# Spilled xt chunks: stores issued from the Pool queue, reload before the last layer split in two, and a few post-step places shifted

A Trainium2 kernel in raw Bass, reviewed for correctness before it was run.

## The reference

~~~python
import numpy as np
import jax
import jax.numpy as jnp
def _softmax(x, axis=-1):
    return jax.nn.softmax(x, axis=axis)
def _gelu(x):
    return jax.nn.gelu(x, approximate=True)
def _silu(x):
    return jax.nn.silu(x)
def _sigmoid(x):
    return jax.nn.sigmoid(x)
def _layernorm(x, axis=-1, eps=1e-05):
    m = jnp.mean(x, axis=axis, keepdims=True)
    v = jnp.var(x, axis=axis, keepdims=True)
    return (x - m) / jnp.sqrt(v + eps)
def _scatter_add(tgt, idx, src, axis=0):
    return tgt.at[idx].add(src)
def _segment_sum(src, seg, n):
    return jax.ops.segment_sum(src, seg, n)
kernel_name = 'mk_adj_resnorm_d4_adj_r2_2f38fe'
def setup_inputs(seed: int=0):
    np.random.seed(seed)
    _w = jnp.asarray
    def _rec_inputs():
        import jax
        import jax.numpy as jnp
        _gk = jax.random.key(seed)
        x = -0.0005207 + 1.001 * jax.random.normal(jax.random.fold_in(_gk, 1), (4096, 128), jnp.float32)
        _w = (1.0 + jnp.arange(4096, dtype=jnp.float32)) ** (-0.5)
        _w = _w / _w.mean()
        _pij = jnp.clip(0.00195312 * _w[:, None] * _w[None, :], 0.0, 1.0)
        _a = jax.random.uniform(jax.random.fold_in(_gk, 2), (4096, 4096)) < _pij
        _a = jnp.logical_or(_a, jnp.eye(4096, dtype=bool))
        _af = _a.astype(jnp.float32)
        _af = _af * jax.random.uniform(jax.random.fold_in(_gk, 3), (4096, 4096), jnp.float32, 0.05, 1)
        adj = _af
        return (x, adj)
    x, adj = _rec_inputs()
    def _L0_gnn_setup():
        import jax, jax.numpy as jnp
        import numpy as np
        N, DIM = (8192, 128)
        def _gru_cell(x, h, W_ih, W_hh, b_ih, b_hh):
            gi = x @ W_ih.T + b_ih
            gh = h @ W_hh.T + b_hh
            i_r, i_z, i_n = jnp.split(gi, 3, axis=-1)
            h_r, h_z, h_n = jnp.split(gh, 3, axis=-1)
            r = jax.nn.sigmoid(i_r + h_r)
            z = jax.nn.sigmoid(i_z + h_z)
            n = jnp.tanh(i_n + r * h_n)
            return (1.0 - z) * n + z * h
        key = jax.random.key(seed)
        ks = jax.random.split(key, 8)
        states = jax.random.normal(ks[0], (N, DIM), dtype=jnp.float32)
        adj = jax.random.uniform(ks[1], (N, N), dtype=jnp.float32)
        s = 1.0 / np.sqrt(DIM)
        W_msg = jax.random.uniform(ks[2], (DIM, DIM), minval=-s, maxval=s, dtype=jnp.float32)
        b_msg = jax.random.uniform(ks[3], (DIM,), minval=-s, maxval=s, dtype=jnp.float32)
        W_ih = jax.random.uniform(ks[4], (3 * DIM, DIM), minval=-s, maxval=s, dtype=jnp.float32)
        W_hh = jax.random.uniform(ks[5], (3 * DIM, DIM), minval=-s, maxval=s, dtype=jnp.float32)
        b_ih = jax.random.uniform(ks[6], (3 * DIM,), minval=-s, maxval=s, dtype=jnp.float32)
        b_hh = jax.random.uniform(ks[7], (3 * DIM,), minval=-s, maxval=s, dtype=jnp.float32)
        return {'states': states, 'adj': adj, 'W_msg': W_msg, 'b_msg': b_msg, 'W_ih': W_ih, 'W_hh': W_hh, 'b_ih': b_ih, 'b_hh': b_hh}
    _L0_gnn_all = _L0_gnn_setup()
    _L0_gnn_in = {k: v for k, v in _L0_gnn_all.items() if k in ('W_msg', 'b_msg', 'W_ih', 'W_hh', 'b_ih', 'b_hh')}
    del _L0_gnn_all
    def _L1_gnn_setup():
        import jax, jax.numpy as jnp
        import numpy as np
        N = 4096
        D_IN = 128
        D_OUT = 128
        key = jax.random.key(seed)
        k1, k2, k3 = jax.random.split(key, 3)
        node_features = jax.random.normal(k1, (N, D_IN), dtype=jnp.float32)
        adj_matrix = jax.random.uniform(k2, (N, N), dtype=jnp.float32)
        limit = float(np.sqrt(6.0 / (D_IN + D_OUT)))
        weight = jax.random.uniform(k3, (D_IN, D_OUT), dtype=jnp.float32, minval=-limit, maxval=limit)
        bias = jnp.zeros((D_OUT,), dtype=jnp.float32)
        return {'node_features': node_features, 'adj_matrix': adj_matrix, 'weight': weight, 'bias': bias}
    _L1_gnn_all = _L1_gnn_setup()
    _L1_gnn_in = {k: v for k, v in _L1_gnn_all.items() if k in ('weight', 'bias')}
    del _L1_gnn_all
    def _L2_gnn_setup():
        import jax, jax.numpy as jnp
        import numpy as np
        N, IN, H, C = (2048, 128, 4, 32)
        HC = H * C
        EDGE_P = 0.008
        def _linear_params(key, fan_in, fan_out, bias=True):
            k1, k2 = jax.random.split(key)
            lim = 1.0 / np.sqrt(fan_in)
            W = jax.random.uniform(k1, (fan_in, fan_out), jnp.float32, -lim, lim)
            if not bias:
                return W
            b = jax.random.uniform(k2, (fan_out,), jnp.float32, -lim, lim)
            return (W, b)
        def _transformer_conv(x, adj, Wq, bq, Wk, bk, Wv, bv, Ws, bs, Wb):
            n = x.shape[0]
            q = (x @ Wq + bq).reshape(n, H, C)
            k = (x @ Wk + bk).reshape(n, H, C)
            v = (x @ Wv + bv).reshape(n, H, C)
            attn = jnp.einsum('nhc,mhc->hnm', q, k) / np.float32(np.sqrt(C))
            mask = adj == 0.0
            neg = jnp.where(mask[None], -jnp.inf, attn)
            m = jnp.max(neg, axis=-1, keepdims=True)
            all_inf = jnp.isneginf(m)
            e = jnp.where(mask[None], 0.0, jnp.exp(neg - jnp.where(all_inf, 0.0, m)))
            denom = jnp.sum(e, axis=-1, keepdims=True)
            alpha = e / jnp.where(denom == 0.0, 1.0, denom)
            out = jnp.einsum('hnm,mhc->hnc', alpha, v)
            out = jnp.transpose(out, (1, 2, 0)).reshape(n, C * H)
            x_r = x @ Ws + bs
            beta = jax.nn.sigmoid(jnp.concatenate([out, x_r, out - x_r], axis=-1) @ Wb)
            return beta * x_r + (1.0 - beta) * out
        key = jax.random.key(seed)
        ks = jax.random.split(key, 7)
        x = jax.random.normal(ks[0], (N, IN), jnp.float32)
        adj = (jax.random.uniform(ks[1], (N, N)) < EDGE_P).astype(jnp.float32)
        Wq, bq = _linear_params(ks[2], IN, HC)
        Wk, bk = _linear_params(ks[3], IN, HC)
        Wv, bv = _linear_params(ks[4], IN, HC)
        Ws, bs = _linear_params(ks[5], IN, HC)
        Wb = _linear_params(ks[6], 3 * HC, 1, bias=False)
        return dict(x=x, adj=adj, Wq=Wq, bq=bq, Wk=Wk, bk=bk, Wv=Wv, bv=bv, Ws=Ws, bs=bs, Wb=Wb)
    _L2_gnn_all = _L2_gnn_setup()
    _L2_gnn_in = {k: v for k, v in _L2_gnn_all.items() if k in ('Wq', 'bq', 'Wk', 'bk', 'Wv', 'bv', 'Ws', 'bs', 'Wb')}
    del _L2_gnn_all
    def _L3_gnn_setup():
        import jax, jax.numpy as jnp
        import numpy as np
        MIN_NORM = 1e-15
        BALL_EPS = 0.004
        C_IN = 1.0
        C_OUT = 1.0
        def _norm(x):
            return jnp.clip(jnp.linalg.norm(x, axis=-1, keepdims=True), MIN_NORM, None)
        def artanh(x):
            return jnp.arctanh(jnp.clip(x, -1.0 + 1e-07, 1.0 - 1e-07))
        def proj(x, c):
            norm = _norm(x)
            maxnorm = (1.0 - BALL_EPS) / jnp.sqrt(c)
            return jnp.where(norm > maxnorm, x / norm * maxnorm, x)
        def expmap0(u, c):
            sc = jnp.sqrt(c)
            un = _norm(u)
            return jnp.tanh(sc * un) * u / (sc * un)
        def logmap0(p, c):
            sc = jnp.sqrt(c)
            pn = _norm(p)
            return artanh(sc * pn) * p / (sc * pn)
        def mobius_add(x, y, c):
            x2 = jnp.sum(x * x, -1, keepdims=True)
            y2 = jnp.sum(y * y, -1, keepdims=True)
            xy = jnp.sum(x * y, -1, keepdims=True)
            num = (1 + 2 * c * xy + c * y2) * x + (1 - c * x2) * y
            denom = 1 + 2 * c * xy + c * c * x2 * y2
            return num / jnp.clip(denom, MIN_NORM, None)
        def mobius_matvec(m, x, c):
            sc = jnp.sqrt(c)
            xn = _norm(x)
            mx = x @ m.T
            mxn = _norm(mx)
            res = jnp.tanh(mxn / xn * artanh(sc * xn)) * mx / (mxn * sc)
            zero_rows = jnp.all(mx == 0, axis=-1, keepdims=True)
            return jnp.where(zero_rows, jnp.zeros_like(res), res)
        key = jax.random.key(seed)
        k1, k2, k3, k4 = jax.random.split(key, 4)
        N, din, dout = (8192, 128, 128)
        x = jax.random.normal(k1, (N, din), dtype=jnp.float32) * 0.01
        adj = jax.random.uniform(k2, (N, N), dtype=jnp.float32)
        adj = adj / jnp.sum(adj, axis=-1, keepdims=True)
        bound = math_bound = float(np.sqrt(2.0) * np.sqrt(6.0 / (din + dout)))
        weight = jax.random.uniform(k3, (dout, din), dtype=jnp.float32, minval=-bound, maxval=bound)
        bias = jax.random.normal(k4, (dout,), dtype=jnp.float32) * 0.01
        return {'x': x, 'adj': adj, 'weight': weight, 'bias': bias}
    _L3_gnn_all = _L3_gnn_setup()
    _L3_gnn_in = {k: v for k, v in _L3_gnn_all.items() if k in ('weight', 'bias')}
    del _L3_gnn_all
    return {'x': x, 'adj': adj, 'L0_gnn_W_msg': _L0_gnn_in['W_msg'], 'L0_gnn_b_msg': _L0_gnn_in['b_msg'], 'L0_gnn_W_ih': _L0_gnn_in['W_ih'], 'L0_gnn_W_hh': _L0_gnn_in['W_hh'], 'L0_gnn_b_ih': _L0_gnn_in['b_ih'], 'L0_gnn_b_hh': _L0_gnn_in['b_hh'], 'L1_gnn_weight': _L1_gnn_in['weight'], 'L1_gnn_bias': _L1_gnn_in['bias'], 'L2_gnn_Wq': _L2_gnn_in['Wq'], 'L2_gnn_bq': _L2_gnn_in['bq'], 'L2_gnn_Wk': _L2_gnn_in['Wk'], 'L2_gnn_bk': _L2_gnn_in['bk'], 'L2_gnn_Wv': _L2_gnn_in['Wv'], 'L2_gnn_bv': _L2_gnn_in['bv'], 'L2_gnn_Ws': _L2_gnn_in['Ws'], 'L2_gnn_bs': _L2_gnn_in['bs'], 'L2_gnn_Wb': _L2_gnn_in['Wb'], 'L3_gnn_weight': _L3_gnn_in['weight'], 'L3_gnn_bias': _L3_gnn_in['bias']}
def reference(x, adj, L0_gnn_W_msg, L0_gnn_b_msg, L0_gnn_W_ih, L0_gnn_W_hh, L0_gnn_b_ih, L0_gnn_b_hh, L1_gnn_weight, L1_gnn_bias, L2_gnn_Wq, L2_gnn_bq, L2_gnn_Wk, L2_gnn_bk, L2_gnn_Wv, L2_gnn_bv, L2_gnn_Ws, L2_gnn_bs, L2_gnn_Wb, L3_gnn_weight, L3_gnn_bias):
    import jax
    import jax.numpy as jnp
    def _L0_gnn_ref(states, adj, W_msg, b_msg, W_ih, W_hh, b_ih, b_hh):
        import jax, jax.numpy as jnp
        import numpy as np
        N, DIM = (8192, 128)
        def _gru_cell(x, h, W_ih, W_hh, b_ih, b_hh):
            gi = x @ W_ih.T + b_ih
            gh = h @ W_hh.T + b_hh
            i_r, i_z, i_n = jnp.split(gi, 3, axis=-1)
            h_r, h_z, h_n = jnp.split(gh, 3, axis=-1)
            r = jax.nn.sigmoid(i_r + h_r)
            z = jax.nn.sigmoid(i_z + h_z)
            n = jnp.tanh(i_n + r * h_n)
            return (1.0 - z) * n + z * h
        agg = adj @ states
        msg = jax.nn.relu(agg @ W_msg.T + b_msg)
        return _gru_cell(msg, states, W_ih, W_hh, b_ih, b_hh)
    def _L1_gnn_ref(node_features, adj_matrix, weight, bias):
        import jax, jax.numpy as jnp
        import numpy as np
        N = 4096
        D_IN = 128
        D_OUT = 128
        n = adj_matrix.shape[0]
        a_hat = adj_matrix + jnp.eye(n, dtype=adj_matrix.dtype)
        d_hat = jnp.sum(a_hat, axis=1)
        d_inv_sqrt = jnp.where(d_hat > 0, jax.lax.rsqrt(d_hat), 0.0)
        adj_normalized = d_inv_sqrt[:, None] * a_hat * d_inv_sqrt[None, :]
        support = node_features @ weight
        out = adj_normalized @ support + bias
        return out
    def _L2_gnn_ref(x, adj, Wq, bq, Wk, bk, Wv, bv, Ws, bs, Wb):
        import jax, jax.numpy as jnp
        import numpy as np
        N, IN, H, C = (2048, 128, 4, 32)
        HC = H * C
        EDGE_P = 0.008
        def _linear_params(key, fan_in, fan_out, bias=True):
            k1, k2 = jax.random.split(key)
            lim = 1.0 / np.sqrt(fan_in)
            W = jax.random.uniform(k1, (fan_in, fan_out), jnp.float32, -lim, lim)
            if not bias:
                return W
            b = jax.random.uniform(k2, (fan_out,), jnp.float32, -lim, lim)
            return (W, b)
        def _transformer_conv(x, adj, Wq, bq, Wk, bk, Wv, bv, Ws, bs, Wb):
            n = x.shape[0]
            q = (x @ Wq + bq).reshape(n, H, C)
            k = (x @ Wk + bk).reshape(n, H, C)
            v = (x @ Wv + bv).reshape(n, H, C)
            attn = jnp.einsum('nhc,mhc->hnm', q, k) / np.float32(np.sqrt(C))
            mask = adj == 0.0
            neg = jnp.where(mask[None], -jnp.inf, attn)
            m = jnp.max(neg, axis=-1, keepdims=True)
            all_inf = jnp.isneginf(m)
            e = jnp.where(mask[None], 0.0, jnp.exp(neg - jnp.where(all_inf, 0.0, m)))
            denom = jnp.sum(e, axis=-1, keepdims=True)
            alpha = e / jnp.where(denom == 0.0, 1.0, denom)
            out = jnp.einsum('hnm,mhc->hnc', alpha, v)
            out = jnp.transpose(out, (1, 2, 0)).reshape(n, C * H)
            x_r = x @ Ws + bs
            beta = jax.nn.sigmoid(jnp.concatenate([out, x_r, out - x_r], axis=-1) @ Wb)
            return beta * x_r + (1.0 - beta) * out
        return _transformer_conv(x, adj, Wq, bq, Wk, bk, Wv, bv, Ws, bs, Wb)
    def _L3_gnn_ref(x, adj, weight, bias):
        import jax, jax.numpy as jnp
        import numpy as np
        MIN_NORM = 1e-15
        BALL_EPS = 0.004
        C_IN = 1.0
        C_OUT = 1.0
        def _norm(x):
            return jnp.clip(jnp.linalg.norm(x, axis=-1, keepdims=True), MIN_NORM, None)
        def artanh(x):
            return jnp.arctanh(jnp.clip(x, -1.0 + 1e-07, 1.0 - 1e-07))
        def proj(x, c):
            norm = _norm(x)
            maxnorm = (1.0 - BALL_EPS) / jnp.sqrt(c)
            return jnp.where(norm > maxnorm, x / norm * maxnorm, x)
        def expmap0(u, c):
            sc = jnp.sqrt(c)
            un = _norm(u)
            return jnp.tanh(sc * un) * u / (sc * un)
        def logmap0(p, c):
            sc = jnp.sqrt(c)
            pn = _norm(p)
            return artanh(sc * pn) * p / (sc * pn)
        def mobius_add(x, y, c):
            x2 = jnp.sum(x * x, -1, keepdims=True)
            y2 = jnp.sum(y * y, -1, keepdims=True)
            xy = jnp.sum(x * y, -1, keepdims=True)
            num = (1 + 2 * c * xy + c * y2) * x + (1 - c * x2) * y
            denom = 1 + 2 * c * xy + c * c * x2 * y2
            return num / jnp.clip(denom, MIN_NORM, None)
        def mobius_matvec(m, x, c):
            sc = jnp.sqrt(c)
            xn = _norm(x)
            mx = x @ m.T
            mxn = _norm(mx)
            res = jnp.tanh(mxn / xn * artanh(sc * xn)) * mx / (mxn * sc)
            zero_rows = jnp.all(mx == 0, axis=-1, keepdims=True)
            return jnp.where(zero_rows, jnp.zeros_like(res), res)
        mv = mobius_matvec(weight, x, C_IN)
        res = proj(mv, C_IN)
        hyp_bias = proj(expmap0(bias[None, :], C_IN), C_IN)
        h = proj(mobius_add(res, hyp_bias, C_IN), C_IN)
        xt = logmap0(h, C_IN)
        support_t = adj @ xt
        h = proj(expmap0(support_t, C_IN), C_IN)
        xt = jax.nn.relu(logmap0(h, C_IN))
        h = proj(expmap0(xt, C_OUT), C_OUT)
        return h
    x = _layernorm(x + _L0_gnn_ref(x, adj, L0_gnn_W_msg, L0_gnn_b_msg, L0_gnn_W_ih, L0_gnn_W_hh, L0_gnn_b_ih, L0_gnn_b_hh), axis=-1)
    x = _layernorm(x + _L1_gnn_ref(x, adj, L1_gnn_weight, L1_gnn_bias), axis=-1)
    x = _layernorm(x + _L2_gnn_ref(x, adj, L2_gnn_Wq, L2_gnn_bq, L2_gnn_Wk, L2_gnn_bk, L2_gnn_Wv, L2_gnn_bv, L2_gnn_Ws, L2_gnn_bs, L2_gnn_Wb), axis=-1)
    x = _layernorm(x + _L3_gnn_ref(x, adj, L3_gnn_weight, L3_gnn_bias), axis=-1)
    return x
_drawn_inputs = setup_inputs
def setup_inputs(seed=0):
    import zlib
    import numpy as np
    out = dict(_drawn_inputs(seed))
    spreads = {'L1_gnn_bias': (0.0, 0.1)}
    factors = {'L0_gnn_b_msg': 7.326,
     'L0_gnn_b_hh': 4.343,
     'L2_gnn_bq': 8.0,
     'L2_gnn_bk': 8.0,
     'L3_gnn_bias': 8.0}
    for name, (base, spread) in spreads.items():
        noise = np.random.default_rng([zlib.crc32(name.encode()), seed]).standard_normal(out[name].shape)
        drawn = base * np.exp(spread * noise) if base else spread * noise
        out[name] = jnp.asarray(drawn.astype(out[name].dtype))
    for name, factor in factors.items():
        out[name] = (out[name] * factor).astype(out[name].dtype)
    return out
~~~

## The kernel before

This version passed the check below.

Parts that the change does not touch are left out, as marked.

~~~python
import math
from contextlib import ExitStack
import concourse.bass as bass
from concourse import mybir
F32 = mybir.dt.float32
F32R = mybir.dt.float32r
BF16 = mybir.dt.bfloat16
ALU = mybir.AluOpType
ACT = mybir.ActivationFunctionType
AX = mybir.AxisListType
P = 128
N = 4096
CONSTS = 6
GRU_WEIGHTS = 7
WEIGHTS = 12
TILES = N // P
CHUNK = 512
CHUNKS = N // CHUNK
TPC = CHUNK // P
SLOTS = 8
JPS = TILES // SLOTS
HELD = 3
H, C = 4, 32
BLOCK = 1024
BLOCKS = N // BLOCK
COLS = TPC * BLOCKS
UPB = BLOCK // P
HALF = BLOCK // 2
SETS = N // (2 * BLOCK)
SPC = TPC * SETS
UPS = 2 * UPB
UPT = SETS * UPS
UPC = TPC * UPT
SCORE_SCALE = 1.0 / float(C) ** 0.5
MASKED = -1.0e30
HIGHEST = 1.0e20
LN_EPS = 1e-5
EXP_AND_LN = "natural_log_exp_and_others"
MIN_NORM = 1e-15
MAX_NORM = 1.0 - 0.004
ARTANH_MAX = 1.0 - 1e-7
ARTANH_MAX_NORM = math.atanh(MAX_NORM)
TURNED = 8
ATTENDS = {4: (-4, -3, -2, -1), 8: (0, 1, 2, 3, 4, 5), 14: (6, 7, 8, 9, 10, 11)}
BLOCK_TURN_AT = {13: 1, 14: 2, 15: 6}
GROUPS = ((13, 14, 15),)
VECTOR_PLACES = ()
VECTOR_ALSO = (5, 6, 7, 19, 25, 27, 38, 54, 58, 59, 66, 69, 82, 86, 87, 91, 92, 97, 99, 103, 119, 121, 123)
VECTOR_NOT = ()
EXP_MOVED = {9: 6, 13: 12, 17: 18, 21: 22, 25: 26, 29: 27, 33: 34, 37: 38, 41: 40, 45: 44, 49: 52, 53: 55, 57: 58, 61: 60, 65: 67, 69: 70, 73: 72, 77: 76, 81: 82, 89: 86, 93: 91, 97: 99, 101: 102, 105: 103, 109: 108, 117: 119, 125: 123}
SCORE_LEAD = 13
EXP_LEAD = 4
FIRST_LEAD = 10
FIRST_SCORES = {2: (10,), 4: (11,), 8: (12, 13), 10: (14, 15), 12: (16, 17), 14: (18, 19), 16: (20, 21)}
FIRST_EXPS = {10: 4, 11: 5, 13: 6, 15: 7}
BIAS_LEAD = 6
MASK_AHEAD = 7
MASKS = 2
SPILLED = (0, 1, 2, 3, 4, 5)
MIX_COLUMN = 2
COPY_OUT_AT = 4
OUT_AT = 7
WEIGH_AT = 8
ADD_AT = 11
BELOW_AT = 12
WEIGHTS_AT = 14
X3_AT = 58
MX_AT = 65
def is_zero(c):
    return isinstance(c, int) and c == 0
def score_ahead(c, k, lead, last_chunk):
    i = k // 2 + lead
    if i < COLS * H:
        return c, i // H, i % H
    return None if last_chunk else (c + 1, i // H - COLS, i % H)
def scores_at(c, k, first, last_chunk):
    if first and k <= max(FIRST_SCORES):
        return [(0, i // H, i % H) for i in FIRST_SCORES.get(k, ())]
    ahead = score_ahead(c, k, SCORE_LEAD, last_chunk)
# ... lines 80 to 90 left out
GROUP_SETS = CHUNKS * SPC - 1
PE_UNITS = [k for k in range(UPC) if k % UPS not in BLOCK_TURN_AT]
LAST_UNITS = [k for k in range(UPC - UPS, UPC) if k % UPS in BLOCK_TURN_AT]
LAST_BY_VECTOR, LAST_BY_SCALAR = LAST_UNITS[0::2], LAST_UNITS[1::2]
# ... lines 95 to 103 left out
class TurnBanks:
    BANKS = (4, 5, 6)
# ... lines 106 to 132 left out
TURN_BANKS = TurnBanks()
LAST_USE = TURN_BANKS.uses.index(("unit", PE_UNITS[-1]))
LAST_BLOCK_CHUNK = CHUNKS - BLOCK // CHUNK
# ... lines 136 to 149 left out
BY_VECTOR = [k for k in PE_UNITS if (k % 16 in VECTOR_PLACES or k in VECTOR_ALSO) and k not in VECTOR_NOT]
BY_SCALAR = [k for k in PE_UNITS if k not in BY_VECTOR]
EXP_PLACES = [EXP_MOVED.get(k, k) for k in range(1, UPC, 4)]
def build_program(nc, adj_cols, adj, x_tiles, x_t, w_msg, b_msg, w_ih, w_hh, b_ih, b_hh, w_gcn, b_gcn,
                  w_q, b_q, w_k, b_k, w_vs, b_vs, w_beta, w_hyp, b_hyp, out):
    x1_dram = nc.dram_tensor("x1_dram", [P, TILES * P], F32)
    x2_dram = nc.dram_tensor("x2_dram", [P, TILES * P], F32)
    root_dram = nc.dram_tensor("root_dram", [P, TILES * P], F32)
    x3_dram = nc.dram_tensor("x3_dram", [P, TILES * P], F32)
    q4_dram = nc.dram_tensor("q4_dram", [CHUNKS, 2, H, C, CHUNK], F32)
    xt_dram = nc.dram_tensor("xt_dram", [len(SPILLED), P, CHUNK], F32)
    group_dram = nc.dram_tensor("group_dram", [len(GROUPS), P, 3 * CHUNK], F32)
    k4_dram = nc.dram_tensor("k4_dram", [CHUNKS, 2, H, C, CHUNK], F32)
    with ExitStack() as ctx:
        def sb(name, shape, dt=F32):
            return ctx.enter_context(nc.sbuf_tensor(name, shape, dt))
        def sem(name):
            return ctx.enter_context(nc.semaphore(name))
# ... lines 168 to 205 left out
        RING = SLOTS * JPS * CHUNK
# ... lines 207 to 218 left out
        SPARE = JPS * CHUNK // P
# ... lines 220 to 233 left out
        bank = ctx.enter_context(nc.psum_tensor("bank", [P, 8, CHUNK], F32))
# ... lines 235 to 257 left out
        GP = Steps("degree", "msg", "r", "z", "n_in", "n_hid", "y_turned", "x1_turned", "support")
        GA = Steps("agg", "msg", "r", "z", "n", "x1_t")
        GV = Steps("degree", "deg_on", "hn", "rhn", "npre", "diff", "zdiff", "nz", "y", "bn6", "bn", "x1", "dinv", "scaled")
        GG = Steps("deg_max", "deg_pow", "eps", "rstd")
# ... lines 262 to 265 left out
        CP = Steps("turned", "x2_turned", "k", "q", "vs")
        CA = Steps("agg", "x2_t", "k_hi", "q_hi")
        CV = Steps("self", "dinv", "y", "bn6", "bn", "x2", "k_lo", "q_lo", "v", "root")
        CG = Steps("x1_bias", "eps", "rstd")
        adj_landed = [sem(f"adj_landed{s}") for s in range(MASKS)]
        q4_landed = [sem(f"q4_landed{s}") for s in range(2)]
        bias_ready = sem("bias_ready")
        scores_ready = sem("scores_ready")
        masked_ready = sem("masked_ready")
        exp_ready = sem("exp_ready")
        unit_turned = sem("unit_turned")
        unit_copied_act = sem("unit_copied_act")
        unit_copied_dve = sem("unit_copied_dve")
        unit_used = sem("unit_used")
        blocks_turned = [sem(f"blocks_turned{i}") for i in range(len(GROUPS))]
        group_out = [sem(f"group_out{i}") for i in range(len(GROUPS))]
        group_landed = [sem(f"group_landed{i}") for i in range(len(GROUPS))]
        xt_out, xt_in_place = sem("xt_out"), sem("xt_in_place")
        rows_pe, rows_act, rows_dve, rows_pool = [sem(f"rows_{e}") for e in ("pe", "act", "dve", "pool")]
        TP = Steps("turned")
        TA = Steps("weights", "copied")
        TV = Steps("rowshift", "below", "wide", "out")
        TG = Steps("wsum", "rowsum", "noedge", "guard", "recip", "mix")
        att_pe, att_act, att_dve, att_pool = [sem(f"att_{e}") for e in ("pe", "act", "dve", "pool")]
        att_in, att_x3_out = sem("att_in"), sem("att_x3_out")
        AP_ = Steps("x3_turned", "mx")
        AA = Steps("ez", "x3_t", "mx", "ln_a", "ln_b", "tanh", "ln_c", "ln_d")
        AV = Steps("zz", "one_ez", "beta", "bn6", "bn", "x3", "xx", "mm", "mh", "hh")
        AG = Steps("zo", "zr", "z", "diff", "sum", "root_b", "y", "eps", "rstd", "x3sq", "mxsq", "mxhb",
                   "xn", "xn_max", "mn", "mn_max", "xn_min", "xn_inv", "arg", "a", "a_half", "arg2", "mn_inv",
                   "g_min", "g", "g2", "x2", "xy", "xy2", "x2y2", "den", "den_max", "den_inv",
                   "a_num", "a_g", "A", "b_num", "B", "bias_b", "mx_a", "h", "hsq", "hn", "hn_max", "pn", "hn_inv", "fa", "fa_half",
                   "fac", "xt")
        hyp_pe, hyp_act, hyp_dve, hyp_pool = [sem(f"hyp_{e}") for e in ("pe", "act", "dve", "pool")]
        hyp_in, hyp_out = sem("hyp_in"), sem("hyp_out")
        HP = Steps("turned")
        HA = Steps("agg", "relu", "uu", "tanh")
        HV = Steps("rr", "un_max", "un_inv", "fac", "ww", "wn", "wn_inv", "fw", "f2", "y", "bn6", "bn", "out")
        HG = Steps("rr_root", "un", "eps", "rstd")
        block = ctx.enter_context(nc.Block())
        @block.sync
        def _(sp):
            def load_ring(layer, c, first, slots=range(SLOTS)):
                for s in slots:
                    turn = layer * CHUNKS + c
                    if layer == 0 and first:
                        sp.dma_start(stat_x[:, s * JPS:(s + 1) * JPS, :].rearrange("p t f -> p (t f)"),
                                     x_tiles[:, s * JPS * P:(s + 1) * JPS * P]).then_inc(x_in[s], 16)
                    if first and layer == 2 and s % 4 == 0:
                        sets = CHUNKS * SPC - 2 + s // 4 + 1
                        sp.wait_ge(unit_turned, pe_turns(sets * UPS))
# ... lines 317 to 366 left out
            def load_mask_ahead(c, n):
                ahead = c * COLS + n + MASK_AHEAD
                if ahead < CHUNKS * COLS:
                    load_mask(ahead // COLS, ahead % COLS)
            def attention_loads(c):
                for st in range(SPC):
                    g = c * SPC + st
                    if g < GROUP_SETS:
                        store_group(g, 0)
                    load_mask_ahead(c, 2 * st - 1 if g == 0 else 2 * st)
                    if g < GROUP_SETS:
                        load_group(g, 0)
                    if g == 0:
                        load_mask_ahead(c, 2 * st)
                    load_mask_ahead(c, 2 * st + 1)
                    if st == 0 and c - 2 in SPILLED:
                        store_xt(c - 2)
                    if st % SETS == 0:
                        ahead = c * TPC + st // SETS + 2
                        if ahead < CHUNKS * TPC:
                            load_queries(ahead // TPC, ahead % TPC, False)
                    if st == 4 and c > 0:
                        store_x3(c - 1)
                if c == CHUNKS - 1:
                    load_ring(2, 0, True, range(4))
                load_residuals(c)
            def store_xt(c):
                sp.wait_ge(att_pool, AG(c, "xt"))
                sp.dma_start(xt_dram[c - SPILLED[0], :, :], mx_g).then_inc(xt_out, 16)
            def load_xt():
                sp.wait_ge(bias_ready, CHUNKS * COLS)
                for i in range(len(GROUPS)):
                    sp.wait_ge(group_out[i], 16 * GROUP_SETS)
                sp.wait_ge(unit_used, GROUP_SETS * UPS)
                for i in range(len(SPILLED)):
                    sp.wait_ge(xt_out, 16 * (i + 1))
                    sp.dma_start(spilled[:, i * CHUNK:(i + 1) * CHUNK], xt_dram[i, :, :]).then_inc(xt_in_place, 16)
            def load_residuals(c):
                if c == 0:
                    sp.wait_ge(gcn_q_out, 32 * CHUNKS)
                    sp.wait_ge(gcn_root_out, 16 * CHUNKS)
                    sp.wait_ge(gcn_x2_out, 16 * CHUNKS)
                else:
                    sp.wait_ge(att_pool, AG(c - 1, "h"))
                    sp.wait_ge(att_x3_out, 16 * c)
                sp.dma_start(x2_g, x2_dram[:, bass.ds(c * CHUNK, CHUNK)]).then_inc(att_in, 16)
                sp.dma_start(root_g, root_dram[:, bass.ds(c * CHUNK, CHUNK)]).then_inc(att_in, 16)
            def store_x3(c):
                sp.wait_ge(att_dve, AV(c, "x3"))
                sp.dma_start(x3_dram[:, bass.ds(c * CHUNK, CHUNK)], x3_g).then_inc(att_x3_out, 16)
            sp.wait_ge(gru_pe, GP(CHUNKS - 1, "y_turned"))
            load_mask(0, 0)
# ... lines 419 to 432 left out
            for g in range(4):
                sp.dma_start(k4[g * C:(g + 1) * C, :, last * CHUNK:CHUNKS * CHUNK].bitcast(F32),
                             k4_dram[last, g % 2, :, :, :].rearrange("h c n -> c h n")).then_inc(gcn_k4_last_in, 16)
            sp.wait_ge(gcn_act, CA(last, "q_hi"))
            sp.wait_ge(gcn_dve, CV(last, "q_lo"))
            for i in range(2):
                sp.dma_start(q4_dram[last, i, :, :, :].rearrange("h c n -> (h c) n"),
                             q_parts[:, i, :].bitcast(F32)).then_inc(gcn_q_out, 16)
            load_mask(0, 4)
            sp.wait_ge(gcn_dve, CV(last, "root"))
            sp.dma_start(root_dram[:, last * CHUNK:CHUNKS * CHUNK], root_out).then_inc(gcn_root_out, 16)
            for m in range(5, MASK_AHEAD - 1):
                load_mask(0, m)
            for c in range(CHUNKS):
                attention_loads(c)
            load_xt()
            load_ring(2, 0, True, range(4, SLOTS))
            def load_slot(c, s, multiplied):
                sp.wait_ge(ring_multiplied, 2 * CHUNKS * SLOTS + multiplied)
                sp.dma_start(ring[:, s, :, :].rearrange("p j i -> p (j i)"), adj_cols[c, s, :, :]
                             ).then_inc(ring_landed[s], 16)
            for c in range(1, HELD):
                for s in range(SLOTS - 1):
                    load_slot(c, s, (c - 1) * (SLOTS - 1) + s + 1)
                if c == 1:
                    sp.wait_ge(unit_used, CHUNKS * UPC)
                sp.dma_start(spare_slots[c - 1].rearrange("p j i -> p (j i)"), adj_cols[c, SLOTS - 1, :, :]
                             ).then_inc(spare_landed[c - 1], 16)
            store_x3(CHUNKS - 1)
            for s in range(SLOTS - 1):
                load_slot(HELD, s, (HELD - 1) * (SLOTS - 1) + s + 1)
# ... lines 464 to 469 left out
        def _(pe):
            def turn4(dst_bank, src):
                for t in range(4):
                    last = pe.transpose(bank[:, dst_bank, t * P:(t + 1) * P], src[:, t * P:(t + 1) * P], ident[:, :])
                return last
            def product(layer, c, hooks, to=0, slots=range(SLOTS), skipped=0):
                stat = stat_x if layer == 0 else stat_s
                for s in slots:
                    landed = layer * CHUNKS + c + 1 - (skipped if s == SLOTS - 1 else 0)
                    pe.wait_ge(ring_landed[s], 16 * landed)
                    for j in range(JPS):
                        jt = s * JPS + j
# ... lines 482 to 534 left out
            def gcn_hooks(c):
                return {1: [lambda: turn_agg(c)], 5: [lambda: turn_x2(c)], 6: [lambda: project(c)],
                        SLOTS - 1: [lambda: pe.wait_ge(gcn_dve, CV(c, "q_lo"))]}
            pe.wait_ge(x_in[0], 16)
            product(0, 0, {s: [lambda s=s: pe.wait_ge(x_in[s + 1], 16)] for s in range(SLOTS - 1)})
            pe.wait_ge(gru_weights_in, 16 * GRU_WEIGHTS)
            pe.wait_ge(consts_set, CONSTS)
# ... lines 542 to 549 left out
            hooks[5] = hooks.pop(6)
            hooks[6] = hooks.pop(SLOTS - 1) + [lambda: pe.wait_ge(gru_dve, GV(CHUNKS - 1, "scaled"))]
            product(1, 0, hooks)
            pe.wait_ge(weights_in, 16 * WEIGHTS)
# ... lines 554 to 572 left out
            def turn_bank(c, first, use):
# ... lines 574 to 576 left out
                if prev[0] == "unit":
                    k = prev[1]
                    if k in BY_VECTOR:
                        pe.wait_ge(unit_copied_dve, (c - chunks) * len(BY_VECTOR) + BY_VECTOR.index(k) + 1)
                    else:
                        pe.wait_ge(unit_copied_act, (c - chunks) * len(BY_SCALAR) + BY_SCALAR.index(k) + 1)
                elif prev[0] == "out":
                    pe.wait_ge(rows_dve, TV((c - chunks) * TPC + prev[1] - 1, "wide"))
                else:
                    pe.wait_ge(att_act, AA(c - chunks - 1, {"x3": "x3_t", "mx": "mx"}[prev[0]]))
            def wait_for_copy(c, k):
                if k in LAST_BY_VECTOR:
# ... lines 589 to 595 left out
            def turn_unit(c, k, first):
                st, u = k // UPS, k % UPS
                if u == 0:
                    pe.wait_ge(exp_ready, (c * SPC + st) * H + H)
                if k in LAST_UNITS:
                    wait_for_copy(c, last_bank_before(k))
# ... lines 602 to 636 left out
            def turn_x3(c, dst, body_c=None):
                pe.wait_ge(att_dve, AV(c, "x3"))
                if body_c is not None:
                    turn_bank(body_c, False, ("x3",))
# ... lines 641 to 649 left out
            def attention(c, first, last_chunk):
                for k in range(UPC):
# ... lines 652 to 661 left out
                    if k % UPT == OUT_AT:
                        if k >= UPT:
                            turn_out(c, k // UPT - 1, c, first, ("out", k // UPT))
                        elif not first:
                            turn_out(c - 1, TPC - 1, c, first, ("out", 0))
                    if k == X3_AT and not first:
                        turn_x3(c - 1, TURN_BANKS.bank(("x3",)), c)
                    if k == MX_AT and not first:
                        mobius_product(c - 1, TURN_BANKS.bank(("mx",)), c)
                if last_chunk:
# ... lines 672 to 678 left out
            scores(0, 1, 0, True)
            project(CHUNKS - 1, lambda: scores(0, 1, 1, True))
            for i in range(H + 2, FIRST_LEAD):
                scores(0, i // H, i % H, True)
            pe.wait_ge(gcn_dve, CV(CHUNKS - 1, "root"))
            attention(0, True, False)
            for c in range(1, CHUNKS - 1):
                attention(c, False, False)
            attention(CHUNKS - 1, False, True)
            def turn_u(c):
                pe.wait_ge(hyp_act, HA(c, "agg"))
                turn4(1, agg_t).then_inc(hyp_pe, 1)
            last = CHUNKS - 1
            pe.wait_ge(att_pool, AG(last - 2, "xt"))
            def final_out():
                pe.wait_ge(rows_act, TA(last * TPC + TPC - 1, "copied"))
                turn_sets(1).then_inc(rows_pe, 1)
            HELD_BANKS = (0, 4, 5)
            pe.wait_ge(xt_in_place, 16 * len(SPILLED))
            product(2, 0, {0: [final_out], 5: [lambda: pe.wait_ge(att_pool, AG(last - 1, "xt"))],
                           6: [lambda: turn_x3(last, 2)]}, slots=range(SLOTS - 1))
            product(2, 1, {0: [lambda: mobius_product(last, 3)]}, to=HELD_BANKS[1], slots=range(SLOTS - 1))
            product(2, 2, {}, to=HELD_BANKS[2], slots=range(SLOTS - 1))
            pe.wait_ge(att_pool, AG(last, "xt"))
            product(2, 0, {}, slots=[SLOTS - 1])
            for i, spare in enumerate(spare_slots):
                pe.wait_ge(spare_landed[i], 16)
                for j in range(JPS):
                    mm_ = pe.matmul(bank[:, HELD_BANKS[i + 1], :], stat_s[:, TILES - JPS + j, :], spare[:, j, :],
                                    start=False, stop=(j == JPS - 1))
                mm_.then_inc(ring_multiplied, 1)
            turn_u(0)
            turns = {3: {5: 1}, 4: {2: 2, 6: 3}, 5: {2: 4}, 6: {1: 5}, 7: {1: 6}}
            for c in range(HELD, CHUNKS):
                to = 0 if c % 2 else 4
                pe.wait_ge(hyp_act, HA({3: 0, 4: 1}.get(c, c - 2), "agg"))
                product(2, c, {s: [lambda u=u: turn_u(u)] for s, u in turns[c].items()}, to=to, skipped=HELD - 1)
            turn_u(last)
        @block.scalar
        def _(act):
# ... lines 719 to 801 left out
            gcn(CHUNKS - 1, False, 1)
            def exponent(c, st, h):
                t, s_ = st // SETS, st % SETS
                act.wait_ge(masked_ready, (c * COLS + 2 * st + 1) * H + h + 1)
                i = s_ * H + h
                act.activation(cols[:, s_, h, :], cols[:, s_, h, :], ACT.Exp, bias=shift[:, t % 2, 1, i:i + 1],
# ... lines 808 to 828 left out
            def post_steps(c, x3_bank, mx_bank, logs_at=121):
                def beta_exp():
                    act.wait_ge(att_dve, AV(c, "zz"))
                    act.activation(ez, zz, ACT.Exp, scale=-1.0).then_inc(att_act, 1)
                def copy_x3():
                    act.wait_ge(att_pe, AP_(c, "x3_turned"))
                    act.activation(x3_t, bank[:, x3_bank, :], ACT.Copy).then_inc(att_act, 1)
                def copy_mx():
                    act.wait_ge(att_pe, AP_(c, "mx"))
                    act.activation(mx_g, bank[:, mx_bank, :], ACT.Copy).then_inc(att_act, 1)
                def logs(name):
                    act.wait_ge(att_pool, AG(c, name))
                    act.activation(t1, s3, ACT.Ln, bias=1.0, scale=1.0).then_inc(att_act, 1)
                    act.activation(t2, s3, ACT.Ln, bias=1.0, scale=-1.0).then_inc(att_act, 1)
                def arg_tanh():
                    act.wait_ge(att_pool, AG(c, "arg2"))
                    act.activation(s4, s4, ACT.Tanh).then_inc(att_act, 1)
                    act.preload_act_table_set(EXP_AND_LN)
# ... lines 847 to 878 left out
            for place in sorted(final):
                final[place]()
            act.wait_ge(att_pool, AG(CHUNKS - 1, "xt"))
            def hyperbolic(c, from_bank, multiplied):
                if is_zero(c):
# ... lines 884 to 905 left out
        def _(dve):
            def row_stats(src, sem_):
                for t in range(TPC):
                    last = dve.bn_stats(bn6[:, 6 * t:6 * t + 6], src[:, t * P:(t + 1) * P])
                last.then_inc(sem_, 1)
            def mean_and_var(sem_, st, c):
                dve.wait_ge(sem_, st(c, "bn6"))
                dve.nop(nofuse=True)
                for t in range(TPC):
                    last = dve.bn_aggr(mean_var[:, t, :], bn6[:, 6 * t:6 * t + 6])
                last.then_inc(sem_, 1)
            def norm_stats(src, sem_, st, c):
                row_stats(src, sem_)
                mean_and_var(sem_, st, c)
# ... lines 920 to 937 left out
            def gru_steps(c):
                def degree():
# ... lines 940 to 942 left out
                    dve.tensor_scalar(deg_on, deg, 0.0, None, ALU.is_gt).then_inc(gru_dve, 1)
                def gate():
                    dve.wait_ge(gru_pe, GP(c, "n_hid"))
                    dve.tensor_scalar(hn_t, bank[:, 6, :], bhh[:, 2:3], 0.5, ALU.add, ALU.mult).then_inc(gru_dve, 1)
# ... lines 947 to 950 left out
                    dve.tensor_tensor(hn_t, bank[:, 5, :], hn_t, ALU.add).then_inc(gru_dve, 1)
                def blend():
                    dve.wait_ge(gru_act, GA(c, "n"))
                    dve.tensor_tensor(y_t, xt_in, n_t, ALU.subtract).then_inc(gru_dve, 1)
# ... lines 955 to 959 left out
                    dve.tensor_tensor(y_t, y_t, xt_in, ALU.add).then_inc(gru_dve, 1)
                def stats():
                    dve.wait_ge(gru_pe, GP(c, "y_turned"))
                    norm_stats(bank[:, 7, :], gru_dve, GV, c)
# ... lines 964 to 1073 left out
            def turn_blocks(c, k):
                st, u = k // UPS, k % UPS
                i = group_of(k)
                dve.wait_ge(exp_ready, (c * SPC + st) * H + H)
                if c * SPC + st > 0:
                    dve.wait_ge(group_out[i], 16 * (c * SPC + st))
                dve.transpose(group_tiles(blocks[i], len(GROUPS[i]))[:, in_group(k), :, :, :],
                              cols[:, st % SETS, :, u * P:(u + 1) * P].rearrange("p h (j k) -> p h j k", j=P // C)
# ... lines 1082 to 1098 left out
            def add_sets(c, t, first):
                g = c * TPC + t
                dve.wait_ge(rows_dve, TV(g, "wide"))
                if first and t == 0:
                    dve.wait_ge(gcn_q_out, 32 * CHUNKS)
                parts_ = wide.rearrange("p (s h f) -> p s h f", s=SETS, h=H)
                dve.tensor_tensor(o_n[:, t * P:(t + 1) * P].rearrange("p (f h) -> p h f", h=H), parts_[:, 0, :, :],
                                  parts_[:, 1, :, :], ALU.add).then_inc(rows_dve, 1)
            def post_steps(c, norm_h_at=115):
                def beta_logit():
                    dve.wait_ge(att_pool, AG(c, "z"))
                    dve.tensor_reduce(zz, tiles(y_g), AX.X, ALU.add).then_inc(att_dve, 1)
                def gate():
                    dve.wait_ge(att_act, AA(c, "ez"))
                    dve.tensor_scalar(ez, ez, 1.0, None, ALU.add).then_inc(att_dve, 1)
                    dve.wait_ge(att_dve, AV(c, "one_ez"))
                    dve.reciprocal(beta, ez).then_inc(att_dve, 1)
                def stats():
                    dve.wait_ge(att_pool, AG(c, "y"))
                    row_stats(y_g, att_dve)
                def norm():
                    dve.wait_ge(att_pool, AG(c, "rstd"))
                    normalise(x3_g, y_g).then_inc(att_dve, 1)
                def norm_x3():
                    dve.wait_ge(att_pool, AG(c, "x3sq"))
                    dve.tensor_reduce(xx, tiles(y_g), AX.X, ALU.add).then_inc(att_dve, 1)
                def norm_mx():
                    dve.wait_ge(att_pool, AG(c, "mxsq"))
                    dve.tensor_reduce(mm, tiles(y_g), AX.X, ALU.add).then_inc(att_dve, 1)
                def bias_mx():
                    dve.wait_ge(att_pool, AG(c, "mxhb"))
                    dve.tensor_reduce(mh, tiles(root_g), AX.X, ALU.add).then_inc(att_dve, 1)
                def norm_h():
                    dve.wait_ge(att_pool, AG(c, "hsq"))
                    dve.tensor_reduce(hh, tiles(y_g), AX.X, ALU.add).then_inc(att_dve, 1)
                return {25: beta_logit, 33: gate, 41: stats, 45: lambda: mean_and_var(att_dve, AV, c),
                        55: norm, 63: norm_x3, 73: norm_mx, 77: bias_mx, norm_h_at: norm_h}
            def attention(c, first, last_chunk):
                post = post_steps(c - 1, 107 if last_chunk else 115) if not first else {}
                for k in range(UPC):
                    if k % UPT == WEIGH_AT:
                        if k >= UPT:
                            weigh(c, k // UPT - 1, TURN_BANKS.bank(("out", k // UPT)))
                        elif not first:
                            weigh(c - 1, TPC - 1, TURN_BANKS.bank(("out", 0)))
                    if k % 2 == 1:
                        for ahead in scores_at(c, k - 1, first, last_chunk):
                            mask(*ahead, first and k < UPC // 2)
                    if k % UPT == ADD_AT:
                        if k >= UPT:
                            add_sets(c, k // UPT - 1, first)
# ... lines 1150 to 1153 left out
                    for u, place in BLOCK_TURN_AT.items():
                        if k % UPS == place and is_block_turned(c, k - place + u):
                            turn_blocks(c, k - place + u)
                    if k in BY_VECTOR or (last_chunk and k in LAST_BY_VECTOR):
                        copy_unit(c, k, first)
                    if k in post:
# ... lines 1160 to 1221 left out
        def _(pool):
# ... lines 1223 to 1228 left out
            pool.affine_select(out=ident[:, :], in_=ident[:, :], compare_op=ALU.not_equal, fill=1.0, base=0,
                               pattern=[[-1, P]], channel_multiplier=1).then_inc(consts_set, 1)
            def stage(sem_, st):
                def step(c, name, ins):
                    ins.then_inc(sem_, 1)
                    pool.wait_ge(sem_, st(c, name))
                    pool.nop(nofuse=True)
                return step
# ... lines 1237 to 1261 left out
            def gcn_rsqrt(c):
                pool.wait_ge(gcn_dve, CV(c, "bn"))
                rsqrt_var(c, stage(gcn_pool, CG))
            def load_k4(c, landed):
                pool.wait_ge(gcn_k_out, 32 * (c + 1))
                for g in range(4):
                    pool.dma_start(k4[g * C:(g + 1) * C, :, bass.ds(c * CHUNK, CHUNK)].bitcast(F32),
                                   k4_dram[bass.ds(c, 1), g % 2, :, :, :].rearrange("o h c n -> (o c) h n")
                                   ).then_inc(landed, 16)
            add_bias(0)
            gcn_rsqrt(0)
# ... lines 1273 to 1284 left out
            def post_steps(c, factor_at=31):
# ... lines 1286 to 1288 left out
                def ts(name, out_, a, x, op, y=None, op2=None):
                    if op2 is None:
                        step(c, name, pool.tensor_scalar(out_, a, x, None, op))
                    else:
                        step(c, name, pool.tensor_scalar(out_, a, x, y, op, op2))
                def beta_terms():
                    pool.wait_ge(rows_dve, TV(c * TPC + TPC - 1, "out"))
                    pool.wait_ge(att_in, 32 * (c + 1))
                    tt("zo", tiles(y_g), tiles(o_n), per_tile(wbo[:, :]), ALU.mult)
                    if c - 1 in SPILLED:
                        pool.wait_ge(xt_out, 16 * (c - SPILLED[0]))
                    tt("zr", tiles(mx_g), tiles(root_g), per_tile(wbr[:, :]), ALU.mult)
                    tt("z", y_g, y_g, mx_g, ALU.add)
                def residual_terms():
                    tt("diff", root_g, root_g, o_n, ALU.subtract)
                    tt("sum", x2_g, x2_g, o_n, ALU.add)
                def blend():
                    pool.wait_ge(att_dve, AV(c, "beta"))
                    tt("root_b", tiles(root_g), tiles(root_g), beta.unsqueeze(2).to_broadcast([P, TPC, P]), ALU.mult)
                    tt("y", y_g, root_g, x2_g, ALU.add)
                def rs():
                    pool.wait_ge(att_dve, AV(c, "bn"))
                    rsqrt_var(c, step)
                def x3sq():
                    pool.wait_ge(att_dve, AV(c, "x3"))
                    tt("x3sq", y_g, x3_g, x3_g, ALU.mult)
                def mx_terms():
                    pool.wait_ge(att_act, AA(c, "mx"))
                    pool.wait_ge(att_dve, AV(c, "xx"))
                    tt("mxsq", y_g, mx_g, mx_g, ALU.mult)
                    tt("mxhb", tiles(root_g), tiles(mx_g), per_tile(hbias[:, :]), ALU.mult)
                def norms():
                    pool.wait_ge(att_dve, AV(c, "mh"))
                    tt("xn", s1, xx, half, ALU.pow)
                    ts("xn_max", s1, s1, MIN_NORM, ALU.max)
# ... lines 1324 to 1352 left out
                def mobius_sum():
                    tt("bias_b", tiles(root_g), per_tile(hbias[:, :]), s7.unsqueeze(2).to_broadcast([P, TPC, P]),
                       ALU.mult)
                    tt("mx_a", tiles(mx_g), tiles(mx_g), s6.unsqueeze(2).to_broadcast([P, TPC, P]), ALU.mult)
                    tt("h", mx_g, mx_g, root_g, ALU.add)
                    tt("hsq", y_g, mx_g, mx_g, ALU.mult)
                def norms_h():
                    pool.wait_ge(att_dve, AV(c, "hh"))
                    tt("hn", s1, hh, half, ALU.pow)
                    ts("hn_max", s1, s1, MIN_NORM, ALU.max)
                    ts("pn", s3, s1, MAX_NORM, ALU.min)
                    tt("hn_inv", s1, s1, minus_one, ALU.pow)
                def factor():
                    pool.wait_ge(att_act, AA(c, "ln_d"))
                    tt("fa", t1, t1, t2, ALU.subtract)
                    ts("fa_half", t1, t1, 0.5, ALU.mult)
                    tt("fac", s1, s1, t1, ALU.mult)
                    if c == CHUNKS - 2:
                        for i in range(len(GROUPS)):
                            pool.wait_ge(group_out[i], 16 * GROUP_SETS)
                    to = tiles(mx_g) if c in SPILLED else stat_s[:, c * TPC:(c + 1) * TPC, :]
                    tt("xt", to, tiles(mx_g), s1.unsqueeze(2).to_broadcast([P, TPC, P]),
                       ALU.mult)
                return {4: beta_terms, 6: residual_terms, 9: blend, 11: rs, 14: x3sq, 17: mx_terms, 19: norms,
                        21: argument, 23: coefficients, 25: mobius_sum, 28: norms_h, factor_at: factor}
            def block_mix(c, t):
                g = c * TPC + t
                step = stage(rows_pool, TG)
                pool.wait_ge(rows_act, TA(g, "weights"))
                pool.wait_ge(exp_ready, (g + 1) * SETS * H)
                step(g, "wsum", pool.tensor_tensor(mix2, mix, blocksum[:, t % 2, :], ALU.mult))
                step(g, "rowsum", pool.tensor_tensor(rowsum, mix2[:, 0:H], mix2[:, H:2 * H], ALU.add))
                step(g, "noedge", pool.tensor_scalar(noedge, rowsum, 0.0, None, ALU.is_equal))
                step(g, "guard", pool.tensor_tensor(rowsum, rowsum, noedge, ALU.add))
                step(g, "recip", pool.tensor_tensor(rrow, rowsum, minus_one, ALU.pow))
                step(g, "mix", pool.tensor_tensor(mix.rearrange("p (b h) -> p b h", h=H),
                                                  mix.rearrange("p (b h) -> p b h", h=H),
                                                  rrow.unsqueeze(1).to_broadcast([P, SETS, H]), ALU.mult))
            pool.wait_ge(bias_dve, 6)
            pool.wait_ge(bias_act, 3)
            def attention(c, first, last_chunk):
                post = post_steps(c - 1, 30 if last_chunk else 31) if not first else {}
                for n in range(COLS):
                    for half_ in range(2):
                        if half_ == 1:
# ... lines 1398 to 1400 left out
                            elif not last_chunk:
                                mask_bias(c + 1, ahead - COLS, False)
                        if half_ == 1 and n % BLOCKS == MIX_COLUMN:
                            block_mix(c, n // BLOCKS)
                        if 2 * n + half_ in post:
# ... lines 1406 to 1435 left out
def kernel(x, adj, L0_gnn_W_msg, L0_gnn_b_msg, L0_gnn_W_ih, L0_gnn_W_hh, L0_gnn_b_ih, L0_gnn_b_hh,
# ... lines 1437 to 1462 left out
    args = {name: nc.dram_tensor(name, v.shape, F32, kind="ExternalInput").ap() for name, v in arrays.items()}
    out = nc.dram_tensor("out", (P, TILES * P), F32, kind="ExternalOutput").ap()
# ... lines 1465 to 1468 left out
~~~

## The change

The six `xt` chunks that cannot yet live in `stat_s` are spilled to `xt_dram` by the Pool engine as soon as it has computed them, so the sync queue no longer stalls on them. The reload is split. Chunks 0, 1 and 5 come back as soon as the masks and block groups are finished, and chunks 2, 3 and 4 follow once the reloaded units are used, so the last layer's product can start earlier. The Vector statistics and the Pool blend move by a place or two to balance the engines.

~~~diff
--- before.py
+++ after.py
@@ -56,8 +56,10 @@
 BIAS_LEAD = 6
 MASK_AHEAD = 7
 MASKS = 2
 SPILLED = (0, 1, 2, 3, 4, 5)
+FIRST_XT = (0, 1, 5)
+OTHER_XT = (2, 3, 4)
 MIX_COLUMN = 2
 COPY_OUT_AT = 4
 OUT_AT = 7
 WEIGH_AT = 8
@@ -279,9 +281,9 @@
         unit_used = sem("unit_used")
         blocks_turned = [sem(f"blocks_turned{i}") for i in range(len(GROUPS))]
         group_out = [sem(f"group_out{i}") for i in range(len(GROUPS))]
         group_landed = [sem(f"group_landed{i}") for i in range(len(GROUPS))]
-        xt_out, xt_in_place = sem("xt_out"), sem("xt_in_place")
+        xt_out, first_xt_in, xt_in_place = sem("xt_out"), sem("first_xt_in"), sem("xt_in_place")
         rows_pe, rows_act, rows_dve, rows_pool = [sem(f"rows_{e}") for e in ("pe", "act", "dve", "pool")]
         TP = Steps("turned")
         TA = Steps("weights", "copied")
         TV = Steps("rowshift", "below", "wide", "out")
@@ -378,30 +380,31 @@
                         load_group(g, 0)
                     if g == 0:
                         load_mask_ahead(c, 2 * st)
                     load_mask_ahead(c, 2 * st + 1)
-                    if st == 0 and c - 2 in SPILLED:
-                        store_xt(c - 2)
                     if st % SETS == 0:
                         ahead = c * TPC + st // SETS + 2
                         if ahead < CHUNKS * TPC:
                             load_queries(ahead // TPC, ahead % TPC, False)
                     if st == 4 and c > 0:
                         store_x3(c - 1)
                 if c == CHUNKS - 1:
+                    load_first_xt()
                     load_ring(2, 0, True, range(4))
+                    load_other_xt()
                 load_residuals(c)
-            def store_xt(c):
-                sp.wait_ge(att_pool, AG(c, "xt"))
-                sp.dma_start(xt_dram[c - SPILLED[0], :, :], mx_g).then_inc(xt_out, 16)
-            def load_xt():
+            def load_xt(chunks, landed):
+                for i in chunks:
+                    sp.dma_start(spilled[:, i * CHUNK:(i + 1) * CHUNK], xt_dram[i, :, :]).then_inc(landed, 16)
+            def load_first_xt():
                 sp.wait_ge(bias_ready, CHUNKS * COLS)
                 for i in range(len(GROUPS)):
                     sp.wait_ge(group_out[i], 16 * GROUP_SETS)
+                sp.wait_ge(xt_out, 16 * len(SPILLED))
+                load_xt(FIRST_XT, first_xt_in)
+            def load_other_xt():
                 sp.wait_ge(unit_used, GROUP_SETS * UPS)
-                for i in range(len(SPILLED)):
-                    sp.wait_ge(xt_out, 16 * (i + 1))
-                    sp.dma_start(spilled[:, i * CHUNK:(i + 1) * CHUNK], xt_dram[i, :, :]).then_inc(xt_in_place, 16)
+                load_xt(OTHER_XT, xt_in_place)
             def load_residuals(c):
                 if c == 0:
                     sp.wait_ge(gcn_q_out, 32 * CHUNKS)
                     sp.wait_ge(gcn_root_out, 16 * CHUNKS)
@@ -444,9 +447,8 @@
             for m in range(5, MASK_AHEAD - 1):
                 load_mask(0, m)
             for c in range(CHUNKS):
                 attention_loads(c)
-            load_xt()
             load_ring(2, 0, True, range(4, SLOTS))
             def load_slot(c, s, multiplied):
                 sp.wait_ge(ring_multiplied, 2 * CHUNKS * SLOTS + multiplied)
                 sp.dma_start(ring[:, s, :, :].rearrange("p j i -> p (j i)"), adj_cols[c, s, :, :]
@@ -693,10 +695,10 @@
             def final_out():
                 pe.wait_ge(rows_act, TA(last * TPC + TPC - 1, "copied"))
                 turn_sets(1).then_inc(rows_pe, 1)
             HELD_BANKS = (0, 4, 5)
-            pe.wait_ge(xt_in_place, 16 * len(SPILLED))
-            product(2, 0, {0: [final_out], 5: [lambda: pe.wait_ge(att_pool, AG(last - 1, "xt"))],
+            pe.wait_ge(first_xt_in, 16 * len(FIRST_XT))
+            product(2, 0, {0: [final_out], 1: [lambda: pe.wait_ge(xt_in_place, 16 * len(OTHER_XT))], 5: [lambda: pe.wait_ge(att_pool, AG(last - 1, "xt"))],
                            6: [lambda: turn_x3(last, 2)]}, slots=range(SLOTS - 1))
             product(2, 1, {0: [lambda: mobius_product(last, 3)]}, to=HELD_BANKS[1], slots=range(SLOTS - 1))
             product(2, 2, {}, to=HELD_BANKS[2], slots=range(SLOTS - 1))
             pe.wait_ge(att_pool, AG(last, "xt"))
@@ -1130,9 +1132,9 @@
                     dve.tensor_reduce(mh, tiles(root_g), AX.X, ALU.add).then_inc(att_dve, 1)
                 def norm_h():
                     dve.wait_ge(att_pool, AG(c, "hsq"))
                     dve.tensor_reduce(hh, tiles(y_g), AX.X, ALU.add).then_inc(att_dve, 1)
-                return {25: beta_logit, 33: gate, 41: stats, 45: lambda: mean_and_var(att_dve, AV, c),
+                return {25: beta_logit, 33: gate, 43: stats, 47: lambda: mean_and_var(att_dve, AV, c),
                         55: norm, 63: norm_x3, 73: norm_mx, 77: bias_mx, norm_h_at: norm_h}
             def attention(c, first, last_chunk):
                 post = post_steps(c - 1, 107 if last_chunk else 115) if not first else {}
                 for k in range(UPC):
@@ -1372,9 +1374,12 @@
                             pool.wait_ge(group_out[i], 16 * GROUP_SETS)
                     to = tiles(mx_g) if c in SPILLED else stat_s[:, c * TPC:(c + 1) * TPC, :]
                     tt("xt", to, tiles(mx_g), s1.unsqueeze(2).to_broadcast([P, TPC, P]),
                        ALU.mult)
-                return {4: beta_terms, 6: residual_terms, 9: blend, 11: rs, 14: x3sq, 17: mx_terms, 19: norms,
+                    if c in SPILLED:
+                        pool.wait_ge(att_pool, AG(c, "xt"))
+                        pool.dma_start(xt_dram[c - SPILLED[0], :, :], mx_g).then_inc(xt_out, 16)
+                return {4: beta_terms, 6: residual_terms, 8: blend, 11: rs, 14: x3sq, 17: mx_terms, 19: norms,
                         21: argument, 23: coefficients, 25: mobius_sum, 28: norms_h, factor_at: factor}
             def block_mix(c, t):
                 g = c * TPC + t
                 step = stage(rows_pool, TG)
~~~

## The check

The check is the build for the chip, then a run in the instruction-level simulator with its race detector on. The run must end, and the outputs must be finite and agree with the reference within bounds. The ways it can end:

A. it passes
B. a data race: two accesses to the same memory (SBUF, PSUM or DRAM) that nothing orders, a PSUM bank conflict among them
C. a semaphore race: a wait that different increments can meet, or an increment or clear that is not ordered with a wait and can change what the wait sees
D. deadlock or hang: instructions wait on each other for ever, whether the build finds the cycle, the simulator stops, or the run times out
E. NaN or inf turns up in an output or on the way
F. wrong values: finite, but they differ from the reference by more than the check allows
G. a read of memory that was never written or still holds another tile's data, or an access out of bounds
H. the build refuses the kernel: no space, an operand or instruction that the hardware rules do not allow, or a check of the builder such as low-precision accumulation
I. the chip stops the program with an error

## The review, before the run

**Spill store (`mx_g` to `xt_dram`).** Pool writes `mx_g` in step "xt". It waits `att_pool >= AG(c, "xt")` and then issues the DMA, so the read follows the write. The next writer is "zr" in `beta_terms(c+1)`, behind `pool.wait_ge(xt_out, 16 * (c - SPILLED[0]))`. For chunk 6 that is 96, the sum of all six stores. At each such wait exactly that many stores have been issued, so no later increment can satisfy it early. ScalarE's `copy_mx` of the next chunk depends on x3, hence on "zr". Safe.

**Ordering lost on sync.** The removed `store_xt` also made sync wait for `AG(c-2, "xt")`. `load_residuals(c)` keeps its own waits on `AG(c - 1, "h")` and `att_x3_out`, and `store_x3` waits on `att_dve`. Before the last ring loads, `xt_out >= 96` implies `AG(5, "xt")`. Nothing visible relied on the old wait alone.

**Reload, DRAM side.** `sp.wait_ge(xt_out, 16 * len(SPILLED))` needs all six stores complete, and both loads follow it.

**Reload, SBUF side.** This place deserves the least trust, because the aliases of `spilled` are not shown.
- The old code waited for bias, groups and `unit_used` before any chunk. Now chunks 0, 1 and 5 skip `unit_used`.
- Pool waits on `group_out` before writing chunk 6 of `stat_s`, so the blocks cover chunk 6. A group is `3 * CHUNK` wide, which fits blocks in 5–7, the reloaded group in 2–4, and two chunks of mask space in 0–1. These total eight chunks, all of `stat_s`.
- Under that layout chunk 5 needs `group_out`, 0–1 need `bias_ready`, and 2–4 need `unit_used`. The split does exactly this.
- Should 0–1 hold bias read by VectorE, it is still covered. The last block of set 62 is turned at k = 102 of chunk 7, and the last mask (i = 50 + 13 = 63) is at k = 101. `group_out` at `16 * 63` therefore follows every mask.

**PE reads.** `JPS` and `TPC` are both 4, so slot s reads chunk s.
- `first_xt_in >= 48` precedes slots 0 and 1.
- The hook at 1 waits `xt_in_place >= 48`. Layer 0 uses the hook of slot s to wait for `x_in[s + 1]`, so this wait precedes slot 2.
- Chunk 5 is in the first group. Chunk 6 keeps its `AG(last - 1, "xt")` hook, and chunk 7 keeps its own wait.
- Each semaphore receives three DMAs of 16 and is waited at the full sum.

**PSUM.** Product (2, 0) may start earlier in bank 0. The last set's `exp_ready` already orders it after the masks that read the score banks. The turn banks 4 and 5 are reused many times with `turn_bank` waits after x3 and mx (k = 58, 65). PE's wait no longer implies `AG(6, "h")`, and no bank needs that.

**Deadlock.**
- `load_residuals(7)` now sits behind `unit_used >= 63 * 16`. Only `beta_terms(7)` waits for it, after the attention loop, so PE can reach that count without it.
- Store and load of group 62 are issued at st = 6, before `load_first_xt`.
- The last bias comes at Pool slot 19 of chunk 7 and needs nothing later from sync.

**Moved places.**
- Blend at Pool slot 8 waits for beta at Vector k = 33. Vector then needs mask i = 29, column 7, whose bias is made at Pool slot 3.
- `rs` at slot 11 waits for k = 47, which needs i = 36, column 9, made at slot 7. There is no cycle.
- Stats at 43 still precede the aggregate at 47 and the norm at 55. The `AV` and `AG` step order is unchanged.

**Build and numerics.** One semaphore is added. Pool already issues plain DMAs in `load_k4`. The store is 128 rows of 2 KiB with no cast. Values and layout are unchanged, and `xt_dram[i]` maps to columns of chunk i as before.

Chances: A 88%, B 5%, C 1%, D 3%, E 0.5%, F 1%, G 0.5%, H 0.8%, I 0.2%.

Forecast: A

## The result

The version failed with a data race.

~~~text
RaceCondition: Single-core race (core 0)
WRITE(arena) without proper synchronization with prior op READ(arena) which is Pool instruction #158, but this WRITE is only synchronized with Pool instructions through #156.
Prior Instruction I-21341 :  PL TensorTensor out=[dt.float32@arena_set+24064:[[25600, 128], [1, 512]]] in=[dt.float32@arena_set+24064:[[25600, 128], [1, 512]], dt.float32@arena_set+23040:[[25600, 128], [1, 512]]] op=AluOpType.add  update:S[att_pool]++1
Current Instruction I-17722 : DVE TensorTensor wait:S[rows_dve]>=19 out=[dt.float32@arena_set+23040:[[25600, 128], [1, 4], [4, 32]]] in=[dt.float32@arena_set+22784:[[25600, 128], [1, 128]], dt.float32@arena_set+22912:[[25600, 128], [1, 128]]] op=AluOpType.add  update:S[rows_dve]++1
~~~

## The repair

A later version passed the same check. Against the failing version:

~~~diff
--- before.py
+++ after.py
@@ -1127,19 +1127,19 @@
                 def norm_mx():
                     dve.wait_ge(att_pool, AG(c, "mxsq"))
                     dve.tensor_reduce(mm, tiles(y_g), AX.X, ALU.add).then_inc(att_dve, 1)
                 def bias_mx():
                     dve.wait_ge(att_pool, AG(c, "mxhb"))
                     dve.tensor_reduce(mh, tiles(root_g), AX.X, ALU.add).then_inc(att_dve, 1)
                 def norm_h():
                     dve.wait_ge(att_pool, AG(c, "hsq"))
                     dve.tensor_reduce(hh, tiles(y_g), AX.X, ALU.add).then_inc(att_dve, 1)
-                return {25: beta_logit, 33: gate, 43: stats, 47: lambda: mean_and_var(att_dve, AV, c),
+                return {25: beta_logit, 33: gate, 42: stats, 46: lambda: mean_and_var(att_dve, AV, c),
                         55: norm, 63: norm_x3, 73: norm_mx, 77: bias_mx, norm_h_at: norm_h}
             def attention(c, first, last_chunk):
                 post = post_steps(c - 1, 107 if last_chunk else 115) if not first else {}
                 for k in range(UPC):
                     if k % UPT == WEIGH_AT:
                         if k >= UPT:
                             weigh(c, k // UPT - 1, TURN_BANKS.bank(("out", k // UPT)))
                         elif not first:
                             weigh(c - 1, TPC - 1, TURN_BANKS.bank(("out", 0)))
~~~

## Why

**The two accesses.** The DVE write has the shape `[1, 4], [4, 32]`, which is the rearranged output of `add_sets`: `o_n[:, t * P:(t + 1) * P].rearrange("p (f h) -> p h f", h=H)`. Its two inputs are adjacent 128-wide halves, the two sets of `wide`. `TV` has four steps, so with one count per step the wait `S[rows_dve]>=19` is 4·4 + 3, that is `TV(4, "wide")`. Then g = 4, so c = 1 and t = 0.

The Pool instruction adds the 512 columns at 23040, where `o_n` begins, in place to a 512-wide buffer at 24064. That is `tt("sum", x2_g, x2_g, o_n, ALU.add)` in `residual_terms`. The Pool post steps run in chunk 1 with `post_steps(c - 1, ...)`, so this is chunk 0's "sum". It needs the old `o_n`, and nothing holds the Vector engine's write of chunk 1's tile 0 back until that read is done.

**What ordered them before.** After the first chunk, `add_sets` itself waits only on `rows_dve`, so it has no wait for the Pool readers of `o_n`. The cover came from another step. `stats` begins with `dve.wait_ge(att_pool, AG(c, "y"))`, and in `AG` the order is "z", "diff", "sum", "root_b", "y". After that wait, everything later on DVE follows "sum".

Now the places. SETS = 2 and UPS = 16, so UPT = 32. `add_sets(c, 0)` runs at k = UPT + ADD_AT = 32 + 11 = 43. With `41: stats` the wait came two places earlier. With `43: stats` both fall in the same trip. There `if k % UPT == ADD_AT:` stands above `if k in post:`, so the write is issued before the wait.

The earlier post steps do not help. `beta_logit` at 25 waits for "z", and `gate` at 33 waits for a result that depends on "z". Both come before "diff" and "sum".

**The numbers in the message.** Pool slot 5 ends with `block_mix(1, 0)`, and slot 6 starts with "diff" and then "sum". If only tensor instructions are counted, the last step of `block_mix` would be #156, "diff" #157 and "sum" #158. That fits "through #156", but the numbering rule and the wait in `weigh` are not shown. On this count "diff", which also reads `o_n`, is uncovered too. The same placement recurs in every chunk from 1 to 7.

**The repair.** The change `42: stats` cures the fault. The wait for "y" again precedes k = 43, so the write is truly ordered after both Pool reads. It does not merely silence the check.

The change of the aggregate from 47 to 46 is not needed for this race. It waits only on "bn6", and moving it keeps the spacing of four places.

The repair leaves the other edits alone: the Pool-issued stores, the split reload, `first_xt_in`, and `8: blend`. They passed the check as they are, so none of them is the cause.

The cover remains implicit, because it depends on `stats` standing below 43. A wait for `AG(c - 1, "sum")` on `att_pool` just before `add_sets(c, 0)` in every chunk after the first would make it explicit (not run).

## On a chip

It could do harm on a chip. The overview page of the Trainium skill says the engines are independent and are ordered only by semaphores, so if Pool lags, "diff" and "sum" would read chunk 1's first tile of `o_n` in place of chunk 0's and give wrong values without an error. Whether real timing ever lets DVE reach k = 43 before Pool has finished slot 6 is not shown.

## The review in hindsight

The review forecast A and gave B 5%. The gap is at this step, which is true as written but stops too soon: "Stats at 43 still precede the aggregate at 47 and the norm at 55. The `AV` and `AG` step order is unchanged."

It checked the moved step only against its own chain of post steps. It did not ask whether the wait inside `stats` served anything besides the data that `stats` reads. Its other work on the moved places looked only for a cycle.

The printed code was enough to point to the fault, although the waits inside `weigh`, `mask` and `copy_unit` are left out. UPT = 32 and ADD_AT = 11 put `add_sets(c, 0)` at k = 43, exactly the new place, and the `ADD_AT` branch stands above `if k in post:`. `add_sets` writes `o_n`, "diff" and "sum" read it on Pool, and after the first chunk `add_sets` waits only on `rows_dve`. Asking which wait releases `o_n` would have led to `AG(c, "y")` in `stats`, and to the loss of that order.

The review placed its least trust in the aliases of `spilled`. The repaired version keeps that reload split unchanged and passes.

## What to carry to other kernels

When a step that contains a wait moves later in an engine's program, list every instruction it moves past, and ask whether any of them relied on that wait. A wait may release a buffer for a later writer that has no wait of its own for that buffer's readers. Where two actions share a loop place, read the order of the branches in the body, since equal place numbers do not say which is issued first. A timing shift of two places deserves the same trace as a new semaphore.
